# A change to a kernel

A Trainium2 kernel in raw Bass. Each change is traced through the code before it is run; then its result is given, and at the end why.

## The inputs

From the reference program:

~~~python
kernel_name = 'mk_vit_tower_postln_d1_tok_img1024_r4_00a3bc'
~~~

The reference program's inputs, by name, type and shape:

~~~text
x: float32 [64, 3, 96, 96]
L0_tok_W: float32 [256, 768]
L0_tok_b: float32 [256]
L0_tok_cls_token: float32 [1, 1, 256]
L0_tok_pos_embed: float32 [1, 37, 256]
L0_attn_Wq: float32 [256, 1024]
L0_attn_Wkv: float32 [256, 2048]
L0_attn_Wout: float32 [1024, 256]
L0_attn_b_out: float32 [256]
L0_attn_pos_emb: float32 [64, 64]
L0_ffn_router_w: float32 [256, 8]
L0_ffn_gate_w: float32 [8, 256, 256]
L0_ffn_up_w: float32 [8, 256, 256]
L0_ffn_down_w: float32 [8, 256, 256]
L0_ffn_shared_gate_w: float32 [256, 512]
L0_ffn_shared_up_w: float32 [256, 512]
L0_ffn_shared_down_w: float32 [512, 256]
~~~

## The kernel

This version passes the check below. Parts that the changes do not touch are left out, as marked.

~~~python
from contextlib import ExitStack
import concourse.bass as bass
from concourse import mybir
ALU = mybir.AluOpType
ACT = mybir.ActivationFunctionType
F32 = mybir.dt.float32
I16 = mybir.dt.int16
I32 = mybir.dt.int32
U32 = mybir.dt.uint32
AX_X = mybir.AxisListType.X
def vit_tower(nc, x, tok_w, tok_b, cls_token, pos_embed, wq, wkv, wout, b_out, cope_emb,
              router_w, gate_w, up_w, down_w, sh_gate_w, sh_up_w, sh_down_w, out):
    P = 128
    IMGS, CH, SIDE, _ = x.shape
    EMB, PD = tok_w.shape
    TOK = pos_embed.shape[1]
    PATCH = 16
    NPH = SIDE // PATCH
    KE = EMB // P
    KP = PD // P
    INNER = wq.shape[1]
    DH = cope_emb.shape[0]
    HEADS = INNER // DH
    FT = INNER // P
    NEXP, _, FF = gate_w.shape
    SH = sh_gate_w.shape[1] // FF
    TOPK = 2
    TPG = 3
    ROWS = TPG * TOK
    G = -(-IMGS // TPG)
    XR = TPG * CH * NPH
    NPAT = TPG * NPH * NPH
    SL = TOK + 2
    SLP = 48
    HB = HEADS // 2
# ... lines 36 to 40 left out
    REC = EMB + TOPK
    TOKENS = G * ROWS
    CAP = -(-G * ROWS // P) * P
    NT = (TOPK * G * ROWS - NEXP) // P + NEXP
    SLOTS = NEXP * CAP + NT * P
    assert NT % 4 == 2 and NEXP == 8 and SLOTS % P == 0 and G % 4 == 2
    assert TOK + 1 < 64 and FF == 256 and EMB == 256 and ROWS <= P
    with ExitStack() as ctx:
        def sb(name, shape, dt=F32):
            return ctx.enter_context(nc.sbuf_tensor(name, shape, dt))
        def sem(name):
            return ctx.enter_context(nc.semaphore(name))
# ... lines 53 to 65 left out
        ident = sb("ident", [P, P])
        same_img = sb("same_img", [P, TPG, TOK])
        own_img = sb("own_img", [P, TPG], I16)
        cope_bd = sb("cope_bd", [P, 2, SLP])
        posb = sb("posb", [P, KE, TOK])
        scan_keep = sb("scan_keep", [P, HEADS, SL])
        iota8 = sb("iota8", [P, NEXP])
        neg_half = sb("neg_half", [P, 1])
        x_sb = sb("x_sb", [XR, PATCH * SIDE])
        xp_sb = sb("xp_sb", [XR, NPH, PATCH * PATCH])
        patT = sb("patT", [P, 2, NPH, XR])
# ... lines 77 to 83 stand in the diff
        simS = sb("simS", [P, HEADS, TOK])
        gate = sb("gate", [P, HEADS, SL])
        u = sb("u", [P, HEADS, SL])
# ... lines 87 to 89 left out
        qpos = sb("qpos", [P, HEADS, TOK], I32)
# ... lines 91 to 99 left out
        attnT = sb("attnT", [P, HEADS, ROWS])
        oT = sb("oT", [P, FT, ROWS])
        res1 = sb("res1", [P, EMB])
        h1 = sb("h1", [P, EMB])
# ... lines 104 to 124 left out
        idf = sb("idf", [P, 1])
# ... lines 126 to 133 left out
        ones = sb("ones", [P, P])
        slot0 = sb("slot0", [P, NEXP])
        no_ids = sb("no_ids", [P, SLOTS // P], U32)
# ... lines 137 to 153 stand in the diff
        CHUNK = PER * P
        chunks = [(row, P, PER) for row in range(0, REAL - CHUNK + 1, CHUNK)]
        if REAL % CHUNK:
            chunks.append((REAL - REAL % CHUNK, REAL % CHUNK, 1))
        NCH = len(chunks)
        assert chunks[-1][1] <= P and chunks[-1][1] % 16 == 0 and REAL - chunks[-1][0] <= CHUNK
# ... lines 160 to 172 stand in the diff
            _, parts, per = chunks[c]
            return recs[c][:parts, :per * REC].rearrange("p (n e) -> p n e", e=REC)
        def y_of(c):
            _, parts, per = chunks[c]
            return ys[c][:parts, :TOPK * per * EMB].rearrange("p (j n e) -> p j n e", j=TOPK, n=per)
        stc = sb("stc", [P, NCH, PER, 6])
        mvc = sb("mvc", [P, NCH, PER, 2])
        vec = sb("vec", [P, NCH, PER])
# ... lines 181 to 187 stand in the diff
        ps_g = ctx.enter_context(nc.psum_tensor("ps_g", [P, 2, 512], F32))
        ps_t = ctx.enter_context(nc.psum_tensor("ps_t", [P, 2, 512], F32))
        ps_e = ctx.enter_context(nc.psum_tensor("ps_e", [P, 2, 512], F32))
# ... lines 191 to 199 left out
        zeroed = sem("zeroed")
        consts = sem("consts")
# ... lines 202 to 211 left out
        qk_sb = sem("qk_sb")
        sim_done = sem("sim_done")
# ... lines 214 to 217 left out
        sim_first = sem("sim_first")
# ... lines 219 to 230 left out
        at_sb = sem("at_sb")
        o_done = sem("o_done")
        ot_sb = sem("ot_sb")
        proj_done = sem("proj_done")
# ... lines 235 to 254 left out
        h1_stored = sem("h1_stored")
        rec_stored = sem("rec_stored")
        ids_stored = sem("ids_stored")
        ids_left = sem("ids_left")
# ... lines 259 to 268 stand in the diff
        tile_gu = sem("tile_gu")
        tile_tanh = sem("tile_tanh")
# ... lines 271 to 274 left out
        tile_y_sb = sem("tile_y_sb")
        tile_stored = [sem(f"tile_stored_{i}") for i in range(4)]
        x_last = sem("x_last")
        recs_in = sem("recs_in")
        rec_end_in = sem("rec_end_in")
        y_in = [sem(f"y_in_{i}") for i in range(NCH)]
# ... lines 281 to 290 left out
        dve_ffn = sem("dve_ffn")
        DVE_ATTN = 17
# ... lines 293 to 305 stand in the diff
            eng.nop(nofuse=True)
        block = ctx.enter_context(nc.Block())
        @block.sync
        def _(sp):
            def load_x(g, row):
                if not first(g):
                    sp.wait_ge(xp_ready, g)
# ... lines 313 to 320 stand in the diff
            sp.dma_start(w_nat[:, :, :], tok_w.rearrange("(t p) d -> p t d", p=P)).then_inc(w_tok, 16)
            load_x(0, 0)
# ... lines 323 to 325 left out
            for h in range(2):
                sp.dma_start(cope_nat[DH * h:DH * h + DH, :], cope_emb).then_inc(w_small, 16)
# ... lines 328 to 347 left out
            sp.wait_ge(consts, N_CONSTS)
            sp.dma_start(ids_d.rearrange("(p n) o -> p (n o)", p=P), no_ids[:, :]).then_inc(ids_zeroed, 16)
# ... lines 350 to 357 left out
            sp.dma_start(x_sb[one:, :], x_rows[(IMGS - TPG) * one:(IMGS - 1) * one, :]).then_inc(x_in, 16)
            for g in range(G - 4, G):
# ... lines 360 to 394 stand in the diff
                             by_token[:, row:row + parts * per, :].rearrange("j (p n) e -> p j (n e)", n=per)
                             ).then_inc(y_in[c], 16)
            for c, (row, parts, per) in enumerate(chunks):
                sp.wait_ge(out_ready, c + 1)
# ... lines 399 to 410 stand in the diff
            nc.gpsimd.memset(same_img[:], 1.0).then_inc(consts, 1)
            nc.gpsimd.memset(neg_half[:], -0.5).then_inc(consts, 1)
            nc.gpsimd.iota(iota8[:], pattern=[[1, NEXP]], base=0, channel_multiplier=0,
                           allow_small_or_imprecise_dtypes=True).then_inc(consts, 1)
            nc.gpsimd.memset(ones[:], 1.0).then_inc(consts, 1)
# ... lines 416 to 425 stand in the diff
                                    pattern=[[-TOK, TPG], [0, TOK]], channel_multiplier=1).then_inc(consts, 1)
# ... lines 427 to 433 stand in the diff
            def regroup(g):
                pool.wait_ge(x_in, g * 16 + 16)
                if not first(g):
                    pool.wait_ge(xt_done, g * 2)
                apart(pool)
# ... lines 439 to 441 left out
            def stage1(g):
# ... lines 443 to 445 left out
                nc.gpsimd.tensor_tensor(htok[:ROWS], htok[:ROWS], bout_b[:ROWS], ALU.add).then_inc(htok_ready, 1)
# ... lines 447 to 449 left out
            def scatter(f):
                pool.wait_ge(slots_ready, f + 1)
                apart(pool)
                for j in range(TOPK):
                    nc.gpsimd.indirect_dma_start(
                        ids_d[:, :], bass.IndirectOffsetOnAxis(ap=slotu[:ROWS, j:j + 1], axis=0),
                        ids[:ROWS, j:j + 1], None).then_inc(ids_stored, 16)
            def numbers_left(f):
                if not first(f):
                    pool.wait_ge(ids_stored, f * 16 * TOPK)
                apart(pool)
                pool.nop().then_inc(ids_left, 1)
# ... lines 462 to 473 left out
            with pool.Fori(2, G - 1) as t:
                middle(t)
            middle(G - 1)
# ... lines 477 to 526 stand in the diff
                nc.gpsimd.tensor_tensor(rsc2[:parts, c, :per], vec[:parts, c, :per],
                                        neg_half[:parts].to_broadcast([parts, per]), ALU.pow).then_inc(rstd2, 1)
                pool.wait_ge(rstd2, c + 1)
                nc.gpsimd.tensor_tensor(shift2[:parts, c, :per], neg_mean[:parts, c, :per], rsc2[:parts, c, :per],
                                        ALU.mult).then_inc(shift_ready, 1)
        @block.tensor
        def _(pe):
# ... lines 534 to 553 left out
            def qk(g, s):
# ... lines 555 to 562 left out
                bank = [ps_t[:, 1], ps_g[:, 0], ps_g[:, 1], ps_t[:, 0]][s]
                w = wq_sb if s < 2 else wkv_sb
                for f in range(4):
                    c = (4 * (s % 2) + f) * P
                    for k in range(KE):
                        mm = nc.tensor.matmul(bank[:, f * ROWS:(f + 1) * ROWS], w[:, k, c:c + P],
# ... lines 569 to 580 stand in the diff
                    pe.wait_ge(sum_read, g)
                bank = [ps_acc, ps_g[:, 1]][s]
# ... lines 583 to 604 left out
            def attend(g, ahead):
                if ahead is not None:
                    pe.wait_ge(sim_sb, ahead * 2 + 2)
                pe.wait_ge(attn_ready, g + 1)
                for s in range(4):
                    bank = (ps_g[:, s] if s < 2 else ps_t[:, s - 2])
                    for i in range(4):
                        mm = nc.tensor.transpose(bank[:ROWS, i * ROWS:(i + 1) * ROWS], attn[:ROWS, 4 * s + i],
                                                 ident[:ROWS, :ROWS])
# ... lines 614 to 628 stand in the diff
                for f in range(FT):
                    if f % 4 == 0:
                        pe.wait_ge(ot_sb, g * 2 + f // 4 + 1)
                    mm = nc.tensor.matmul(ps_s[:ROWS, :EMB], oT[:, f], wout_sb[:, f, :],
                                          start=(f == 0), stop=(f == FT - 1))
                mm.then_inc(proj_done, 1)
            def ffn(f, after, ahead):
# ... lines 636 to 687 left out
            pe.wait_ge(consts, N_CONSTS)
            for s, bank in enumerate([ps_g[:, 0], ps_g[:, 1], ps_t[:, 0]]):
                for j in range(2):
                    for m in range(KE):
                        mm = nc.tensor.transpose(bank[:, j * EMB + m * P:j * EMB + m * P + P],
                                                 w_nat[:, m, (2 * s + j) * P:(2 * s + j + 1) * P], ident[:])
                mm.then_inc(setup_t, 1)
            pe.wait_ge(w_small, 80)
            for m in range(KE):
                mm = nc.tensor.transpose(ps_t[:, 1, m * (TOK + 2):(m + 1) * (TOK + 2)],
                                         pe_nat[:, m * P:(m + 1) * P], ident[:TOK + 2, :TOK + 2])
# ... lines 699 to 705 stand in the diff
                if not first(t):
                    attend(t - 1, t)
                cope_tables(t)
                if ahead is not None:
                    patches(ahead)
                if first(t):
# ... lines 712 to 737 left out
            def transpose_x(t, turn, b):
                pe.wait_ge(tile_x[b], turn * 16 + 16)
# ... lines 740 to 742 left out
                mm.then_inc(tile_xt, 1)
            def experts(four):
                named = nc.tensor.value_load(tile_experts[0:1, bass.ds(four, 1)], min_val=0,
                                             max_val=NEXP ** AT_ONCE - 1)
# ... lines 747 to 757 left out
            def tile(turn, b, ahead, e, e_ahead):
# ... lines 759 to 763 left out
                if ahead >= 3:
                    transpose_x(t + 3, turn + (b + 3) // 4, (b + 3) % 4)
                if ahead >= 2:
                    gate_up_tile(t + 2, i, e_ahead)
                pe.wait_ge(tile_hidt_sb, t + 1)
                for k in range(KE):
                    mm = nc.tensor.matmul(ps_e[:, i, :EMB], hidT[:, i, k],
# ... lines 771 to 778 stand in the diff
            of = experts(0)
            gate_up_tile(0, 0, of[0])
            transpose_x(2, 0, 2)
            gate_up_tile(1, 1, of[1])
            with pe.Fori(0, NT // 4 - 1) as four:
                of = experts(four)
                for b in range(4):
                    tile(four, b, 3, of[b], of[b + 2])
# ... lines 787 to 791 left out
        def _(act):
            def embed(g):
                for half, bank in enumerate([ps_s, ps_acc]):
                    act.wait_ge(xt_done, g * 2 + half + 1)
                    nc.scalar.copy(patT[:, half], bank[:, :NPH * XR].rearrange("p (c n) -> p c n", n=XR)
                                   ).then_inc(xt_sb, 1)
            def qk(g, s):
                bank = [ps_t[:, 1], ps_g[:, 0], ps_g[:, 1], ps_t[:, 0]][s]
                act.wait_ge(qk_done, g * 4 + s + 1)
# ... lines 801 to 819 stand in the diff
                act.wait_ge(tanh_sb, g + 1)
                nc.scalar.activation(gate[:ROWS, :, 1:1 + TOK], th[:ROWS], ACT.Copy, bias=0.5, scale=-0.5
# ... lines 822 to 831 left out
            def h_by_tokens(g):
# ... lines 833 to 835 left out
                nc.scalar.copy(htok[:ROWS], ps_t[:ROWS, 1, :EMB]).then_inc(ht_sb, 1)
# ... lines 837 to 840 left out
            def attend(g):
                for s in range(2):
                    act.wait_ge(o_done, g * 2 + s + 1)
                    nc.scalar.copy(oT[:, 4 * s:4 * s + 4],
                                   ps_e[:, s, :4 * ROWS].rearrange("p (f r) -> p f r", f=4)).then_inc(ot_sb, 1)
# ... lines 846 to 852 left out
            def ffn(f, ahead):
# ... lines 854 to 864 left out
                for i in range(NFF):
                    act.wait_ge(hidt_done, f * NFF + i + 1)
                    nc.scalar.copy(hidT[:, i % 2, :, :ROWS],
                                   [ps_t[:, 0], ps_s][i][:, :KE * ROWS].rearrange("p (k r) -> p k r", k=KE)
                                   ).then_inc(hidt_sb, 1)
                if ahead is not None:
                    for part in range(1, 4):
                        qk(ahead, part)
            act.wait_ge(setup_t, 3)
# ... lines 874 to 880 stand in the diff
                score(t)
                if not first(t):
                    spread(t - 1)
                score_tanh(t)
                if not first(t):
# ... lines 886 to 913 left out
            def x_in_sbuf(t, i):
                act.wait_ge(tile_xt, t + 1)
                nc.scalar.copy(xgT[:, i], x_banks[i][:, :EMB].rearrange("p (k r) -> p k r", k=KE)
                               ).then_inc(tile_xt_sb, 1)
            def tanh_tile(t, i):
                act.wait_ge(tile_gu, t + 1)
                nc.scalar.activation(thg[:, i], ps_g[:, i, :FF], ACT.Tanh, scale=0.5).then_inc(tile_tanh, 1)
# ... lines 921 to 946 left out
        def _(dve):
            class Steps:
                def __init__(self, sem, per):
                    self.sem, self.per, self.n = sem, per, 0
                def did(self, ins):
                    ins.then_inc(self.sem, 1)
                    self.n += 1
                def settle(self, g):
                    dve.wait_ge(self.sem, g * self.per + self.n)
# ... lines 956 to 962 left out
            def embed(g):
                dve.wait_ge(emb_done, g + 1)
                for m in range(KE):
                    src = ps_t[:, 0, m * NPAT:(m + 1) * NPAT].rearrange("p (c b r) -> p c b r", c=NPH, b=TPG)
                    dst = hT[:, m, :, 1:].rearrange("p b (r c) -> p c b r", c=NPH)
                    pos = posb[:, m, 1:].rearrange("p (r c) -> p c r", c=NPH).unsqueeze(2).to_broadcast(
                        [P, NPH, TPG, NPH])
                    V.tensor_tensor(dst, src, pos, ALU.add).then_inc(hT_ready, 1)
            table = ps_e[:ROWS, :, :HB * SLP].rearrange("p s (h a) -> p s h a", a=SLP)
# ... lines 972 to 981 stand in the diff
                        ins = V.copy_predicated(dst, own, src[:, :, :, b * TOK:(b + 1) * TOK])
                        if b < TPG - 1:
# ... lines 984 to 987 left out
            def cope(g, part):
# ... lines 989 to 996 left out
                if part == 3:
                    A.settle(g)
                    V.tensor_tensor(flat(q), flat(u), flat(dE), ALU.subtract).then_inc(q_ready, 1)
# ... lines 1000 to 1026 left out
                if part == 7:
# ... lines 1028 to 1032 left out
                    V.tensor_tensor(lg[:ROWS], nb[:ROWS], mx[:ROWS].unsqueeze(2).to_broadcast([ROWS, HEADS, TOK]),
                                    ALU.subtract).then_inc(logits, 1)
                    A.end()
            def attention(g):
                keep = same_img[:ROWS].rearrange("p b j -> p (b j)").unsqueeze(1).to_broadcast([ROWS, 4, ROWS])
                for s in range(4):
                    bank = (ps_g[:, s] if s < 2 else ps_t[:, s - 2])
                    dve.wait_ge(at_done, g * 4 + s + 1)
                    V.tensor_tensor(attnT[:ROWS, 4 * s:4 * s + 4],
                                    bank[:ROWS, :4 * ROWS].rearrange("p (h r) -> p h r", h=4), keep, ALU.mult
                                    ).then_inc(at_sb, 1)
            def softmax_norm(g):
# ... lines 1045 to 1049 left out
                V.tensor_tensor(lg[:ROWS], ex[:ROWS], rden[:ROWS].unsqueeze(2).to_broadcast([ROWS, HEADS, TOK]),
                                ALU.mult).then_inc(weights, 1)
            def norm1(g):
                dve.wait_ge(proj_done, g + 1)
                dve.wait_ge(htok_ready, g + 1)
                V.tensor_tensor(res1[:ROWS], ps_s[:ROWS, :EMB], htok[:ROWS], ALU.add).then_inc(res1_done, 1)
                dve.wait_ge(res1_done, g + 1)
                S.did(V.bn_stats(st1[:ROWS], res1[:ROWS]))
                S.settle(g)
                apart(dve)
                S.did(V.bn_aggr(mv1[:ROWS], st1[:ROWS]))
# ... lines 1061 to 1067 stand in the diff
                                ).then_inc(h1_ready, 1)
                S.end()
            def router(f, part):
                if part == 0:
                    dve.wait_ge(rout_done, f + 1)
                    F.did(V.tensor_reduce(rmax[:ROWS], ps_s[:ROWS, :NEXP], AX_X, ALU.max))
# ... lines 1074 to 1076 left out
                if part == 1:
# ... lines 1078 to 1093 left out
                    V.tensor_tensor(chosen[:ROWS], c1[:ROWS], c2[:ROWS], ALU.add).then_inc(chosen_ready, 1)
            def hidden_sum(f):
                dve.wait_ge(rec_stored, f * 16 + 1)
                dve.wait_ge(ffn_done, f + 1)
                V.tensor_tensor(rec[:ROWS, :EMB], ps_acc[:ROWS, :EMB], h1[:ROWS], ALU.add).then_inc(sum_read, 1)
                dve.wait_ge(sum_read, f + 2)
                V.tensor_copy(rec[:ROWS, EMB:EMB + TOPK], top[:ROWS, :TOPK]).then_inc(rec_ready, 1)
# ... lines 1101 to 1115 left out
            def hidden(f, i):
# ... lines 1117 to 1121 left out
                V.scalar_tensor_tensor(hid[:ROWS, i % 2], sg[:ROWS, i % 2], 0.5, bank[:, FF:],
                                       ALU.mult, ALU.mult).then_inc(hid_ready, 1)
            def tiles():
                W = Steps(dve_tab, 0)
                dve.wait_ge(counted, 1)
                tiles_of, through, one8 = cnt[:, 0], cnt[:, 1], cnt[:, 2]
                W.did(V.tensor_scalar(tiles_of, ps_s[:, EMB:EMB + NEXP], (P - 1) / 2, 1.0 / P, ALU.add, ALU.mult))
                W.did(V.memset(one8, 1.0))
                W.settle(0)
                W.did(V.tensor_scalar(tiles_of, tiles_of, RNE, -RNE, ALU.add, ALU.add))
                W.settle(0)
# ... lines 1133 to 1155 stand in the diff
                    W.did(V.scalar_tensor_tensor(names[:], names[:], float(NEXP), of_place[n], ALU.mult, ALU.add))
# ... lines 1157 to 1163 stand in the diff
                    router(f, 1)
                    slots(f)
# ... lines 1166 to 1171 left out
                def part(n):
# ... lines 1173 to 1183 left out
            def middle(t):
# ... lines 1185 to 1188 left out
                for part in range(1, 4):
                    cope(t, part)
                norm1(t - 1)
                cope(t, 4)
                cope(t, 5)
# ... lines 1194 to 1200 stand in the diff
            for m in range(KE):
                V.tensor_scalar(posb[:, m, 1:], posT[:, m, 1:TOK], posT[:, m, TOK:TOK + 1], None, ALU.add
                                ).then_inc(tables, 1)
                V.tensor_tensor(hT[:, m, :, 0:1], posT[:, m, 0:1].unsqueeze(1).to_broadcast([P, TPG, 1]),
                                posT[:, m, TOK + 1:].unsqueeze(1).to_broadcast([P, TPG, 1]), ALU.add
                                ).then_inc(tables, 1)
            for h in range(2):
                part = slice(DH * h, DH * h + DH)
                V.tensor_copy(cope_bd[part, h, :SL], cope_nat[part, SL - 1::-1]).then_inc(tables, 1)
            dve.wait_ge(consts, N_CONSTS)
# ... lines 1211 to 1227 left out
            ffn(G - 2, G - 1)
            softmax_norm(G - 1)
# ... lines 1230 to 1235 stand in the diff
                                       ).then_inc(dve_tile, 1)
                dve.wait_ge(dve_tile, t + 1)
                V.scalar_tensor_tensor(hid[:, i], sg[:, i], 0.5, ps_g[:, i, FF:], ALU.mult, ALU.mult
# ... lines 1239 to 1255 stand in the diff
            L = Steps(dve_last, 0)
            def last_pass(c):
                _, parts, per = chunks[c]
                r, y = rec_of(c), y_of(c)
                dve.wait_ge(y_in[c], 16)
                for j in range(TOPK):
                    for n in range(per):
# ... lines 1263 to 1273 left out
                V.tensor_scalar(vec[:parts, c, :per], mvc[:parts, c, :per, 1], EPS, None, ALU.add).then_inc(var2, 1)
                V.tensor_scalar(neg_mean[:parts, c, :per], mvc[:parts, c, :per, 0], -1.0, None, ALU.mult
                                ).then_inc(var2, 1)
            dve.wait_ge(recs_in, 16 * (NCH - 1))
            dve.wait_ge(rec_end_in, 16)
# ... lines 1279 to 1302 left out
~~~

## The check

Each version is built for the chip and then run in the instruction-level simulator with its race detector on. The run must end, and the outputs must be finite and agree with the reference within bounds. A version can fail by a data race, a semaphore race, a deadlock, NaN or inf, wrong values, a read of memory that it has not written, or a refusal by the build. The simulator fills memory that was never written with NaN and refuses most reads of bytes that still belong to an earlier tile.

## Change 1, to the kernel above

~~~diff
--- before.py
+++ after.py
@@ -77,7 +77,6 @@
         hT = sb("hT", [P, KE, TPG, TOK])
         htok = sb("htok", [P, EMB])
         qT = sb("qT", [P, FT, ROWS])
-        qBD = sb("qBD", [P, FT, 2, ROWS])
         kT = sb("kT", [P, FT, ROWS])
         v_sb = sb("v_sb", [P, INNER])
         th = sb("th", [P, HEADS, TOK])
@@ -137,17 +136,23 @@
         tile_no = sb("tile_no", [P, NT])
         past = sb("past", [P, NT, NEXP])
         cnt = sb("cnt", [P, 3, NEXP])
-        tl = sb("tl", [P, 3, NT])
+        past_p = sb("past_p", [P, NEXP])
+        tile_p = sb("tile_p", [P, 1])
+        rows_f = sb("rows_f", [P, 2])
+        tile_rows = sb("tile_rows", [P, 1], U32)
+        tl = sb("tl", [P, NT])
         AT_ONCE = 6
         names = sb("names", [P, NT // 4])
         tile_experts = sb("tile_experts", [P, NT // 4], I32)
-        tile_slot = sb("tile_slot", [P, NT], I32)
-        ids_in = sb("ids_in", [P, 4], U32)
-        ids_t = sb("ids_t", [P, 4], U32)
-        ids_y = sb("ids_y", [P, 4], U32)
+        lists = sb("lists", [P, P], U32)
+        lists_f = sb("lists_f", [P, P])
+        second = sb("second", [P, NT])
+        ids_x = sb("ids_x", [P, NT], U32)
+        ids_y = sb("ids_y", [P, NT], U32)
         spare = attnT[:].rearrange("p h r -> p (h r)")
         xgT = spare[:, :4 * P].rearrange("p (i k r) -> p i k r", i=2, k=KE)
-        y_sb = spare[:, 4 * P:4 * P + 2 * EMB].rearrange("p (i e) -> p i e", i=2)
+        YB = 4
+        y_sb = spare[:, 4 * P:4 * P + YB * EMB].rearrange("p (i e) -> p i e", i=YB)
         xg = attn[:].rearrange("p h b j -> p (h b j)")[:, :4 * EMB].rearrange("p (b e) -> p b e", b=4)
         REAL = IMGS * TOK
         PER = 2
@@ -160,13 +165,14 @@
         def slots_in(t, flat_as, size):
             flat = t[:].rearrange(flat_as)
             return [flat[:, n * size:(n + 1) * size] for n in range(flat.shape[1] // size)]
+        y_more = sb("y_more", [P, TOPK * PER * EMB])
         recs = (slots_in(wq_sb, "p k n -> p (k n)", PER * REC) + slots_in(wout_sb, "p f e -> p (f e)", PER * REC)
                 + slots_in(tokT, "p c e -> p (c e)", PER * REC) + slots_in(qT, "p f r -> p (f r)", PER * REC)
                 + slots_in(kT, "p f r -> p (f r)", PER * REC))
         ys = (slots_in(wkv_sb, "p k n -> p (k n)", TOPK * PER * EMB)
               + slots_in(sgu_sb, "p s k j f -> p (s k j f)", TOPK * PER * EMB)
               + slots_in(sdown_sb, "p f e -> p (f e)", TOPK * PER * EMB)
-              + slots_in(qBD, "p f o r -> p (f o r)", TOPK * PER * EMB)
+              + [y_more[:]]
               + slots_in(v_sb, "p n -> p n", TOPK * PER * EMB) + slots_in(oT, "p f r -> p (f r)", TOPK * EMB))
         assert len(recs) >= NCH and len(ys) >= NCH
         def rec_of(c):
@@ -181,7 +187,7 @@
         neg_mean = sb("neg_mean", [P, NCH, PER])
         rsc2 = sb("rsc2", [P, NCH, PER])
         shift2 = sb("shift2", [P, NCH, PER])
-        h1_d = nc.dram_tensor("h1_d", [TOPK * TOKENS, EMB], F32, kind="Internal").ap()
+        h1_d = nc.dram_tensor("h1_d", [TOKENS, EMB], F32, kind="Internal").ap()
         rec_d = nc.dram_tensor("rec_d", [TOKENS, REC], F32, kind="Internal").ap()
         ids_d = nc.dram_tensor("ids_d", [SLOTS, 1], U32, kind="Internal").ap()
         y_d = nc.dram_tensor("y_d", [TOPK * TOKENS, EMB], F32, kind="Internal").ap()
@@ -259,10 +265,13 @@
         ids_zeroed = sem("ids_zeroed")
         counted = sem("counted")
         tiles_ready = sem("tiles_ready")
-        ids_taken = sem("ids_taken")
-        ids_kept = sem("ids_kept")
+        tiles_named = sem("tiles_named")
+        lists_in = sem("lists_in")
+        lists_num = sem("lists_num")
+        lists_t = sem("lists_t")
+        ids_split = sem("ids_split")
+        ids_ready = sem("ids_ready")
         xg_zeroed = sem("xg_zeroed")
-        tile_ids = [sem(f"tile_ids_{i}") for i in range(4)]
         tile_x = [sem(f"tile_x_{i}") for i in range(4)]
         tile_xt = sem("tile_xt")
         tile_xt_sb = sem("tile_xt_sb")
@@ -293,13 +302,15 @@
         DVE_SOFT = 4
         DVE_FFN = 18
         NFF = SH
-        N_CONSTS = 17
+        N_CONSTS = 18
         def first(g):
             return isinstance(g, int) and g == 0
         x_rows = x.rearrange("b c (r i) w -> (b c r) (i w)", i=PATCH)
         out_rows = out.rearrange("b t e -> (b t) e")
-        def split(t, a0, a1):
-            return t[:ROWS, :, a0:a1].rearrange("p (k h) a -> p k h a", h=4)
+        def heads_of(k):
+            return simS[:ROWS, HB * k:HB * k + HB].rearrange("p (f o) a -> p o f a", o=2)
+        def scores_of(k):
+            return [ps_g, ps_t][k][:ROWS, :, :4 * ROWS].rearrange("p o (f r) -> p o f r", f=4)
         def halves(t, a0, a1):
             return t[:ROWS, :, a0:a1].rearrange("p (k h) a -> p k h a", h=HB)
         def apart(eng):
@@ -313,8 +324,7 @@
                 sp.dma_start(x_sb[:, :], x_rows[bass.ds(row, XR), :]).then_inc(x_in, 16)
             def store_rows(g, row):
                 sp.wait_ge(h1_ready, g + 1)
-                for j in range(TOPK):
-                    sp.dma_start(h1_d[bass.ds(row + j * TOKENS, ROWS), :], h1[:ROWS]).then_inc(h1_stored, 16)
+                sp.dma_start(h1_d[bass.ds(row, ROWS), :], h1[:ROWS]).then_inc(h1_stored, 16)
             def store_rec(g, row):
                 sp.wait_ge(rec_ready, g + 1)
                 sp.dma_start(rec_d[bass.ds(row, ROWS), :], rec[:ROWS]).then_inc(rec_stored, 16)
@@ -360,35 +370,7 @@
                 store_rows(g, g * ROWS)
                 if g < G - 1:
                     store_rec(g, g * ROWS)
-            def load_ids(t, b):
-                slot = nc.sync.value_load(tile_slot[0:1, bass.ds(t, 1)], min_val=0, max_val=SLOTS - P)
-                sp.dma_start(ids_in[:, b:b + 1], ids_d[bass.ds(slot, P), :]).then_inc(tile_ids[b], 16)
-            def load_rec(c, landed):
-                row, parts, per = chunks[c]
-                sp.dma_start(recs[c][:parts, :per * REC],
-                             rec_d[row:row + parts * per, :].rearrange("(p n) e -> p (n e)", n=per)
-                             ).then_inc(landed, 16)
-            sp.wait_ge(proj_done, G)
-            sp.wait_ge(rec_stored, 16 * (G - 1) + 1)
-            for c in range(NCH - 1):
-                load_rec(c, recs_in)
-            sp.wait_ge(tiles_ready, 1)
-            sp.wait_ge(ids_stored, 16 * TOPK * G)
-            for t in range(4):
-                load_ids(t, t)
             store_rec(G - 1, (G - 1) * ROWS)
-            with sp.Fori(0, NT // 4 - 1) as four:
-                for b in range(4):
-                    t = four * 4 + b
-                    sp.wait_ge(ids_taken, t + 1)
-                    load_ids(t + 4, b)
-            for t in range(NT - 6, NT - 4):
-                sp.wait_ge(ids_taken, t + 1)
-                load_ids(t + 4, t % 4)
-            sp.wait_ge(rec_stored, 16 * G + 1)
-            load_rec(NCH - 1, rec_end_in)
-            for b in range(4):
-                sp.wait_ge(tile_stored[b], 16 * -(-(NT - b) // 4))
             by_token = y_d.rearrange("(j n) e -> j n e", j=TOPK)
             for c, (row, parts, per) in enumerate(chunks):
                 sp.dma_start(ys[c][:parts, :TOPK * per * EMB].rearrange("p (j e) -> p j e", j=TOPK),
@@ -399,12 +381,12 @@
                 sp.dma_start(out_rows[row:row + parts * per, :].rearrange("(p n) e -> p (n e)", n=per),
                              ys[c][:parts, :per * EMB]).then_inc(stored, 16)
             sp.wait_ge(stored, 16 * NCH)
-            sp.wait_ge(h1_stored, 16 * TOPK * G)
+            sp.wait_ge(h1_stored, 16 * G)
         N_W_FFN = 16 * (2 + 2 * KE)
         N_W_EXP = 16 * 3 * KE
         @block.gpsimd
         def _(pool):
-            for buf in (qBD, cope_bd, gate):
+            for buf in (cope_bd, gate):
                 nc.gpsimd.memset(buf[:], 0.0).then_inc(zeroed, 1)
             nc.gpsimd.memset(scan_keep[:], 1.0).then_inc(consts, 1)
             nc.gpsimd.memset(ident[:], 1.0).then_inc(consts, 1)
@@ -416,10 +398,11 @@
             nc.gpsimd.memset(earlier_than[:], 1.0).then_inc(consts, 1)
             nc.gpsimd.memset(earlier[:], 0.0).then_inc(consts, 1)
             nc.gpsimd.memset(no_ids[:], TOPK * TOKENS).then_inc(consts, 1)
-            for table, pattern, row in ((slot0, [[CAP, NEXP]], 0), (tile_no, [[1, NT]], 0), (idf, [[0, 1]], 1)):
+            for table, pattern, row in ((slot0, [[CAP, NEXP]], 0), (tile_no, [[1, NT]], 0), (idf, [[0, 1]], 1),
+                                        (tile_p, [[0, 1]], 1)):
                 nc.gpsimd.iota(table[:], pattern=pattern, base=0, channel_multiplier=row,
                                allow_small_or_imprecise_dtypes=True).then_inc(consts, 1)
-            pool.wait_ge(consts, 12)
+            pool.wait_ge(consts, 13)
             nc.gpsimd.affine_select(out=ident[:], in_=ident[:], compare_op=ALU.is_equal, fill=0.0, base=0,
                                     pattern=[[-1, P]], channel_multiplier=1).then_inc(consts, 1)
             nc.gpsimd.affine_select(out=same_img[:], in_=same_img[:], compare_op=ALU.is_ge, fill=0.0, base=0,
@@ -427,7 +410,7 @@
             nc.gpsimd.memset(scan_keep[:, :, SL - 1:SL], 0.0).then_inc(consts, 1)
             nc.gpsimd.affine_select(out=earlier_than[:], in_=earlier_than[:], compare_op=ALU.is_gt, fill=0.0, base=0,
                                     pattern=[[1, P]], channel_multiplier=-1).then_inc(consts, 1)
-            pool.wait_ge(consts, 16)
+            pool.wait_ge(consts, 17)
             nc.gpsimd.affine_select(out=same_img[:], in_=same_img[:], compare_op=ALU.is_ge, fill=0.0,
                                     base=TOK - 1, pattern=[[TOK, TPG], [0, TOK]],
                                     channel_multiplier=-1).then_inc(consts, 1)
@@ -477,50 +460,39 @@
             norm(G - 1, var1, ve1, rs1, rstd1)
             numbers_left(G - 1)
             scatter(G - 1)
-            LAST_ID = TOPK * TOKENS - 1
-            def gather_x(t, turn, b):
-                pool.wait_ge(tile_ids[b], turn * 16 + 16)
+            def gather_x(t, b):
+                nc.gpsimd.indirect_dma_start(xg[:, b], None, h1_d[:, :],
+                                             bass.IndirectOffsetOnAxis(ap=ids_x[:, t:t + 1], axis=0),
+                                             bounds_check=TOKENS - 1, oob_is_err=False).then_inc(tile_x[b], 16)
+            def gather_next(t, b):
+                pool.wait_ge(tile_xt, t - 3)
                 apart(pool)
-                nc.gpsimd.tensor_copy(ids_t[:, b:b + 1], ids_in[:, b:b + 1]).then_inc(ids_taken, 1)
-                pool.wait_ge(ids_taken, t + 1)
-                apart(pool)
-                nc.gpsimd.indirect_dma_start(xg[:, b], None, h1_d[:, :],
-                                             bass.IndirectOffsetOnAxis(ap=ids_t[:, b:b + 1], axis=0),
-                                             bounds_check=LAST_ID, oob_is_err=False).then_inc(tile_x[b], 16)
-            def keep_ids(t, turn, b):
-                pool.wait_ge(tile_x[b], turn * 16 + 16)
-                if not first(turn):
-                    pool.wait_ge(tile_stored[b], turn * 16)
-                apart(pool)
-                nc.gpsimd.tensor_copy(ids_y[:, b:b + 1], ids_t[:, b:b + 1]).then_inc(ids_kept, 1)
-                pool.wait_ge(ids_kept, t + 1)
+                gather_x(t, b)
             def scatter_y(t, b):
                 pool.wait_ge(tile_y_sb, t + 1)
                 apart(pool)
-                nc.gpsimd.indirect_dma_start(y_d[:, :], bass.IndirectOffsetOnAxis(ap=ids_y[:, b:b + 1], axis=0),
-                                             y_sb[:, b % 2], None, bounds_check=LAST_ID, oob_is_err=False
+                nc.gpsimd.indirect_dma_start(y_d[:, :], bass.IndirectOffsetOnAxis(ap=ids_y[:, t:t + 1], axis=0),
+                                             y_sb[:, b], None, bounds_check=TOPK * TOKENS - 1, oob_is_err=False
                                              ).then_inc(tile_stored[b], 16)
-            pool.wait_ge(h1_stored, 16 * TOPK * G)
+            pool.wait_ge(tiles_ready, 1)
+            pool.wait_ge(ids_stored, 16 * TOPK * G)
+            nc.gpsimd.indirect_dma_start(lists[:NT, :], None, ids_d.rearrange("(n p) o -> n (p o)", p=P),
+                                         bass.IndirectOffsetOnAxis(ap=tile_rows[:NT, :], axis=0)
+                                         ).then_inc(lists_in, 16)
             nc.gpsimd.memset(xg[:], 0.0).then_inc(xg_zeroed, 1)
+            pool.wait_ge(lists_in, 16)
+            nc.gpsimd.tensor_copy(lists_f[:NT, :], lists[:NT, :]).then_inc(lists_num, 1)
+            pool.wait_ge(h1_stored, 16 * G)
             pool.wait_ge(xg_zeroed, 1)
-            def ahead(t, turn, b):
-                keep_ids(t, turn, b)
-                pool.wait_ge(tile_xt, t + 1)
-                gather_x(t + 4, turn + 1, b)
+            pool.wait_ge(ids_ready, 2)
+            apart(pool)
             for t in range(4):
-                gather_x(t, 0, t)
-            for t in range(2):
-                ahead(t, 0, t)
-            for t in range(4):
-                ahead(t + 2, (t + 2) // 4, (t + 2) % 4)
-                scatter_y(t, t)
-            with pool.Fori(1, NT // 4 - 1) as four:
-                for b in range(4):
-                    ahead(four * 4 + b + 2, four + (b + 2) // 4, (b + 2) % 4)
-                    scatter_y(four * 4 + b, b)
-            for t in range(NT - 6, NT):
-                if t + 2 < NT:
-                    keep_ids(t + 2, (t + 2) // 4, (t + 2) % 4)
+                gather_x(t, t)
+            for t in range(4, 6):
+                gather_next(t, t % 4)
+            for t in range(NT):
+                if t + 6 < NT:
+                    gather_next(t + 6, (t + 2) % 4)
                 scatter_y(t, t % 4)
             for c, (_, parts, per) in enumerate(chunks):
                 pool.wait_ge(var2, 2 * c + 2)
@@ -569,12 +541,13 @@
                                               hT[:, k], start=(k == 0), stop=(k == KE - 1))
                 mm.then_inc(qk_done, 1)
             def score(g):
-                for s, banks in enumerate([ps_g, ps_t]):
-                    pe.wait_ge(qk_sb, g * 4 + 3 + s)
-                    for i in range(HB):
-                        h = HB * s + i
-                        mm = nc.tensor.matmul(banks[:ROWS, i // 4, i % 4 * ROWS:(i % 4 + 1) * ROWS],
-                                              qBD[:, h // 2, h % 2], kT[:, h // 2], start=True, stop=True)
+                for k in range(2):
+                    pe.wait_ge(qk_sb, g * 4 + 3 + k)
+                    for f in range(4 * k, 4 * k + 4):
+                        for odd in range(2):
+                            part = slice(odd * DH, odd * DH + DH)
+                            mm = nc.tensor.matmul([ps_g, ps_t][k][:ROWS, odd, f % 4 * ROWS:(f % 4 + 1) * ROWS],
+                                                  qT[part, f], kT[part, f], start=True, stop=True)
                     mm.then_inc(sim_done, 1)
             def v_part(g, s):
                 if s == 0 and not first(g):
@@ -614,15 +587,14 @@
                     mm.then_inc(at_done, 1)
                 pe.wait_ge(v_ready, g * 2 + 2)
                 for half in range(2):
-                    for odd in range(2):
-                        for h in range(HB * half + odd, HB * (half + 1), 2):
-                            if odd == 0 and h % 4 == 0:
-                                pe.wait_ge(at_sb, g * 4 + h // 4 + 1)
-                            f = h // 2
-                            mm = nc.tensor.matmul(ps_e[odd * DH:odd * DH + DH, half,
-                                                       f % 4 * ROWS:(f % 4 + 1) * ROWS],
-                                                  v_sb[:ROWS, h * DH:h * DH + DH], attnT[:ROWS, h],
-                                                  start=True, stop=True)
+                    for h in range(HB * half, HB * (half + 1)):
+                        if h % 4 == 0:
+                            pe.wait_ge(at_sb, g * 4 + h // 4 + 1)
+                        f, odd = h // 2, h % 2
+                        mm = nc.tensor.matmul(ps_e[odd * DH:odd * DH + DH, half,
+                                                   f % 4 * ROWS:(f % 4 + 1) * ROWS],
+                                              v_sb[:ROWS, h * DH:h * DH + DH], attnT[:ROWS, h],
+                                              start=True, stop=True)
                     mm.then_inc(o_done, 1)
                 if first(g):
                     pe.wait_ge(w_o, 32)
@@ -699,7 +671,7 @@
             mm.then_inc(setup_t, 1)
             pe.wait_ge(setup_sb, 3)
             pe.wait_ge(tables, 8)
-            pe.wait_ge(zeroed, 3)
+            pe.wait_ge(zeroed, 2)
             def before(t, ahead):
                 score(t)
                 v_part(t, 0)
@@ -771,8 +743,10 @@
                                           down_sb[:, bass.ds(e, 1), k].rearrange("p o f -> p (o f)"),
                                           start=(k == 0), stop=(k == KE - 1))
                 mm.then_inc(tile_y, 1)
+            pe.wait_ge(lists_num, 1)
+            nc.tensor.transpose(ps_e[:, 1, :NT], lists_f[:NT, :], ident[:NT, :NT]).then_inc(lists_t, 1)
             pe.wait_ge(w_exp, N_W_EXP)
-            pe.wait_ge(tiles_ready, 1)
+            pe.wait_ge(tiles_named, 1)
             transpose_x(0, 0, 0)
             pe.wait_ge(sum_read, G + 1)
             transpose_x(1, 0, 1)
@@ -801,19 +775,15 @@
                 src = bank[:, :4 * ROWS].rearrange("p (f r) -> p f r", f=4)
                 if s < 2:
                     fs = slice(4 * s, 4 * s + 4)
-                    nc.scalar.copy(qBD[:DH, fs, 0], src[:DH])
-                    nc.scalar.copy(qBD[DH:, fs, 1], src[DH:])
                     nc.scalar.copy(qT[:, fs], src).then_inc(qk_sb, 1)
                 else:
                     nc.scalar.copy(kT[:, 4 * (s - 2):4 * (s - 2) + 4], src).then_inc(qk_sb, 1)
             def score(g):
-                for s, banks in enumerate([ps_g, ps_t]):
-                    act.wait_ge(sim_done, g * 2 + s + 1)
+                for k in range(2):
+                    act.wait_ge(sim_done, g * 2 + k + 1)
                     if not first(g):
                         act.wait_ge(logits, g)
-                    nc.scalar.copy(split(simS, 0, TOK)[:, 2 * s:2 * s + 2],
-                                   banks[:ROWS, :, :4 * ROWS].rearrange("p k (h r) -> p k h r", h=4)[:, :, :, :TOK]
-                                   ).then_inc(sim_first, 1)
+                    nc.scalar.copy(heads_of(k), scores_of(k)[:, :, :, :TOK]).then_inc(sim_first, 1)
             def score_tanh(g):
                 act.wait_ge(sim_sb, g * 2 + 2)
                 nc.scalar.activation(th[:ROWS], simS[:ROWS], ACT.Tanh, scale=0.5 * SCALE).then_inc(tanh_sb, 1)
@@ -874,7 +844,6 @@
             for s, bank in enumerate([ps_g[:, 0], ps_g[:, 1], ps_t[:, 0]]):
                 nc.scalar.copy(tokT[:, 2 * s:2 * s + 2], bank.rearrange("p (j e) -> p j e", j=2)
                                ).then_inc(setup_sb, 1)
-            act.wait_ge(zeroed, 3)
             def before(t, ahead):
                 if not first(t):
                     softmax_exp(t - 1)
@@ -972,10 +941,9 @@
             def flat(t):
                 return t[:ROWS].rearrange("p h a -> p (h a)")
             def scores(g):
-                for s, banks in enumerate([ps_g, ps_t]):
-                    dve.wait_ge(sim_first, g * 2 + s + 1)
-                    src = banks[:ROWS, :, :4 * ROWS].rearrange("p k (h r) -> p k h r", h=4)
-                    dst = split(simS, 0, TOK)[:, 2 * s:2 * s + 2]
+                for k in range(2):
+                    dve.wait_ge(sim_first, g * 2 + k + 1)
+                    src, dst = scores_of(k), heads_of(k)
                     for b in range(1, TPG):
                         apart(dve)
                         own = own_img[:ROWS, b:b + 1].unsqueeze(2).unsqueeze(3).to_broadcast([ROWS, 2, 4, TOK])
@@ -1061,7 +1029,7 @@
                 S.settle(g)
                 V.tensor_scalar(ve1[:ROWS], mv1[:ROWS, 1:2], EPS, None, ALU.add).then_inc(var1, 1)
                 if not first(g):
-                    dve.wait_ge(h1_stored, g * 16 * TOPK)
+                    dve.wait_ge(h1_stored, g * 16)
                     dve.wait_ge(h1t_done, g)
                 dve.wait_ge(rstd1, g + 1)
                 V.tensor_scalar(h1[:ROWS], res1[:ROWS], mv1[:ROWS, 0:1], rs1[:ROWS], ALU.subtract, ALU.mult
@@ -1133,23 +1101,18 @@
                 W.did(V.tensor_tensor_scan(through, one8, tiles_of, 0.0, ALU.mult, ALU.add))
                 W.settle(0)
                 by_tile = [P, NT, NEXP]
+                W.did(V.tensor_scalar(one8, tiles_of, -1.0, float(CAP // P), ALU.mult, ALU.add))
                 W.did(V.tensor_tensor(past[:], tile_no[:].unsqueeze(2).to_broadcast(by_tile),
                                       through.unsqueeze(1).to_broadcast(by_tile), ALU.is_ge))
                 W.settle(0)
-                W.did(V.tensor_reduce(tl[:, 0], past[:], AX_X, ALU.add))
+                W.did(V.scalar_tensor_tensor(past_p[:], through, tile_p[:], one8, ALU.is_le, ALU.mult))
+                W.did(V.tensor_reduce(tl[:], past[:], AX_X, ALU.add))
                 W.settle(0)
-                W.did(V.tensor_tensor(past[:], past[:], tiles_of.unsqueeze(1).to_broadcast(by_tile), ALU.mult))
+                W.did(V.tensor_reduce(rows_f[:, 0:1], past_p[:], AX_X, ALU.add))
+                W.did(V.tensor_scalar(tl[:], tl[:], float(NEXP - 1), None, ALU.min))
                 W.settle(0)
-                W.did(V.tensor_reduce(tl[:, 1], past[:], AX_X, ALU.add))
-                W.settle(0)
-                W.did(V.tensor_tensor(tl[:, 1], tile_no[:], tl[:, 1], ALU.subtract))
-                W.did(V.tensor_scalar(tl[:, 2], tl[:, 0], float(CAP), None, ALU.mult))
-                W.settle(0)
-                W.did(V.scalar_tensor_tensor(tl[:, 2], tl[:, 1], float(P), tl[:, 2], ALU.mult, ALU.add))
-                W.did(V.tensor_scalar(tl[:, 0], tl[:, 0], float(NEXP - 1), None, ALU.min))
-                W.settle(0)
-                W.did(V.tensor_copy(tile_slot[:], tl[:, 2]))
-                of_place = [tl[:, 0, n:n + NT - AT_ONCE + 1:4] for n in range(AT_ONCE)]
+                V.tensor_tensor(tile_rows[:], rows_f[:, 0:1], tile_p[:], ALU.add).then_inc(tiles_ready, 1)
+                of_place = [tl[:, n:n + NT - AT_ONCE + 1:4] for n in range(AT_ONCE)]
                 W.did(V.tensor_copy(names[:], of_place[-1]))
                 for n in range(AT_ONCE - 2, -1, -1):
                     W.settle(0)
@@ -1157,7 +1120,14 @@
                 W.settle(0)
                 W.did(V.tensor_copy(tile_experts[:], names[:]))
                 W.settle(0)
-                V.nop().then_inc(tiles_ready, 1)
+                V.nop().then_inc(tiles_named, 1)
+            def split_ids():
+                dve.wait_ge(lists_t, 1)
+                V.tensor_scalar(second[:], ps_e[:, 1, :NT], float(TOKENS), -float(TOKENS), ALU.is_ge, ALU.mult
+                                ).then_inc(ids_split, 1)
+                V.tensor_copy(ids_y[:], ps_e[:, 1, :NT]).then_inc(ids_ready, 1)
+                dve.wait_ge(ids_split, 1)
+                V.tensor_tensor(ids_x[:], ps_e[:, 1, :NT], second[:], ALU.add).then_inc(ids_ready, 1)
             def ffn(f, g):
                 if isinstance(f, int) and f == G - 1:
                     router(f, 0)
@@ -1194,7 +1164,7 @@
             for free in (sum_read, rec_stored):
                 dve.nop().then_inc(free, 1)
             dve.wait_ge(setup_t, 4)
-            dve.wait_ge(zeroed, 3)
+            dve.wait_ge(zeroed, 2)
             V.tensor_copy(posT[:], ps_t[:, 1, :KE * (TOK + 2)].rearrange("p (m t) -> p m t", m=KE)
                           ).then_inc(tables, 1)
             dve.wait_ge(tables, 1)
@@ -1230,6 +1200,7 @@
             attention(G - 1)
             norm1(G - 1)
             ffn(G - 1, None)
+            split_ids()
             def hidden_tile(t, i):
                 dve.wait_ge(tile_tanh, t + 1)
                 V.scalar_tensor_tensor(sg[:, i], thg[:, i], 1.0, ps_g[:, i, :FF], ALU.add, ALU.mult
@@ -1239,17 +1210,17 @@
                                        ).then_inc(tile_hid, 1)
             def y_tile(t, turn, b):
                 if turn is not None:
-                    dve.wait_ge(tile_stored[(b + 2) % 4], turn * 16)
+                    dve.wait_ge(tile_stored[b], turn * 16)
                 dve.wait_ge(tile_y, t + 1)
-                V.tensor_copy(y_sb[:, b % 2], ps_e[:, b % 2, :EMB]).then_inc(tile_y_sb, 1)
+                V.tensor_copy(y_sb[:, b], ps_e[:, b % 2, :EMB]).then_inc(tile_y_sb, 1)
             hidden_tile(0, 0)
             for t in range(4):
                 hidden_tile(t + 1, (t + 1) % 2)
-                y_tile(t, 1 if t >= 2 else None, t)
+                y_tile(t, None, t)
             with dve.Fori(1, NT // 4) as four:
                 for b in range(4):
                     hidden_tile(four * 4 + b + 1, (b + 1) % 2)
-                    y_tile(four * 4 + b, four + b // 2, b)
+                    y_tile(four * 4 + b, four, b)
             hidden_tile(NT - 1, 1)
             y_tile(NT - 2, NT // 4, 0)
             y_tile(NT - 1, NT // 4, 1)
~~~

### Trace

1. The diff, in order.
- Hunk 1: `qBD` is dropped.
- Hunk 2: adds `past_p`, `tile_p`, `rows_f`, `tile_rows`, `lists`, `lists_f`, `second`, `ids_x`; `ids_y` widens from `[P, 4]` to `[P, NT]`; `tl` becomes two-dimensional and `y_sb` grows from 2 to 4 slots in `spare` (`attnT`).
- Hunk 3: `y_more` replaces `qBD` in `ys`.
- Hunk 4: `h1_d` shrinks to `[TOKENS, EMB]`.
- Hunk 5: new semaphores; `ids_taken`, `ids_kept` and `tile_ids` go.
- Hunk 6: `N_CONSTS` becomes 18; adds `heads_of` and `scores_of`.
- Hunks 7-9, SP: one store of `h1` per group; id loads, `load_rec`, its calls and the `tile_stored` waits go.
- Pool: memsets, constants, one gather of id lists, an unrolled tile loop.
- PE: `score` on 64-row operands, `attend` loop order, a transpose of `lists_f`.
- ACT: `qBD` copies and the `zeroed` wait go; score copy reshaped.
- DVE: `scores`, `tiles`, `split_ids`, `y_tile`, and counts for `h1_stored` and `zeroed`.

2. Constants. Does `N_CONSTS = 18` match? One iota over `tile_p` is added, and the mid waits move 12 to 13 and 16 to 17. All rise by one. `zeroed` now gets two increments, from `cope_bd` and `gate`, and its waits ask for 2. Closed.

3. ACT loses `act.wait_ge(zeroed, 3)` but still writes `gate`. Can that write meet the memset? It follows `tanh_sb`, after `sim_sb`, after `sim_done`, and PE reaches `score` only after `pe.wait_ge(zeroed, 2)`. Closed by that wait.

4. PE `score`. For k=0, `qT[0:64, f]` and `kT[0:64, f]` write `ps_g[:, 0]`, while the halves at 64 write `ps_g[:, 1]`. These are two row tiles that may run together. The Trainium skill's PSUM page says different row tiles may not access one bank at the same time; here each row tile keeps its own bank. Head 2f+odd lands at `[odd, f % 4]`, and `heads_of` reads `(f o)` as `o f`. The indices agree.

5. `attend`. Alternating `odd` writes partitions 0-63 and 64-127 of one bank, with all contraction rows from `[:ROWS]`. These are column tiles on disjoint quadrants with `start=True, stop=True` each, and no accumulation spans instructions. For half 0, waits on `at_sb` fall at h=0 and h=4; for half 1 at h=8 and h=12. Closed.

6. `tiles`. Row p must be p plus, for each expert already passed, CAP/P minus its tile count. `one8` is rewritten as `CAP // P - tiles_of` after the scan has settled. `past_p` is `(through <= tile_p) * one8`, its sum goes to `rows_f`, and `tile_p` is added. For p past the total the row becomes `NEXP*CAP/P + (p - total)`, below SLOTS/P for p < NT. `past_p`, `tl` and `rows_f` each have a settle before their readers. Closed.

7. Id lists. Pool waits `tiles_ready` and all `ids_stored`, gathers NT rows into `lists`, waits 16 on `lists_in`, and copies them to `lists_f`. PE waits `lists_num`, and the transpose writes `ps_e[:, 1, :NT]`. DVE waits `lists_t` and reads PSUM with one PSUM operand per instruction, `second` being in SBUF. Could tile 1's down matmul overwrite that bank first? It needs `tile_hidt_sb`, which needs `hidden_tile`, and the tile gathers wait `ids_ready` 2. Closed there. An empty id is 2*TOKENS; `ids_x` makes it TOKENS, above the bound TOKENS-1, so it is skipped.

8. Tile ring. `gather_next(4, 0)` waits `tile_xt` 1, the transpose of tile 0. A middle one, t=10, waits 7, the transpose of tile 6, slot 2, matching 10 % 4. `y_tile` at t=4 waits `tile_stored[0]` 16, and t=NT-1 (slot 1) waits NT//4 turns. `ids_y` is never rewritten, so scatters still in flight keep their indices. The ring holds.

9. SP tail. After the change the lines are `store_rec(G - 1, (G - 1) * ROWS)`, then `by_token = ...`, then at once `sp.dma_start(ys[c]..., by_token[:, row:...])`. Between those lines nothing is left out. The removed block held `sp.wait_ge(tile_stored[b], 16 * -(-(NT - b) // 4))` for all four b. What now orders the read of `y_d` after `scatter_y`? SP's last wait before the loads is `sp.wait_ge(rec_ready, G)` inside `store_rec`, from `hidden_sum(G - 1)` on DVE. That is part of `ffn(G - 1, None)`, before `split_ids`.

10. The writer side: Pool's first `scatter_y(0, 0)` waits `tile_y_sb` 1, which DVE posts in `y_tile(0)`, after `split_ids` and `hidden_tile`. SP never waits on it, and Pool's printed scatter path waits on nothing posted by SP's `y_d` loads (`y_in`). So read and writes of `y_d` are unordered in both directions. SP is free to load before any expert tile has run, and then gets unwritten DRAM. The Trainium skill's DMA page says nothing orders DMAs across the 16 engines, and that the issuer must wait on the first DMA's semaphore. Here none is waited.

11. Do the destinations `ys[c]` conflict too? `wkv_sb`, `sgu_sb`, `sdown_sb`, `v_sb` and `oT` were last read by PE before `ffn_done` G, on the printed uses, and `rec_ready` follows that. `y_more` is new. The finding is confined to `y_d`.

12. `load_rec` is also gone, with the increments of `recs_in` (NCH-1 loads) and `rec_end_in`. DVE still has `dve.wait_ge(recs_in, 16 * (NCH - 1))` and `dve.wait_ge(rec_end_in, 16)`. `load_rec` was local to the SP function, and its calls alone supplied the full counts. On the printed lines these waits are never met. DVE would stop before `last_pass`, and SP at `out_ready`. That is a hang, but only after all tiles have been scattered.

13. `h1_stored`: one DMA per group, so the waits become `16 * G` and `g * 16`. Consistent. The `proj_done` wait that went with the block guarded only the `recs` loads.

14. Ranking. Two faults hold on every schedule: the `y_d` loads unordered with the scatters, and the waits on `recs_in` and `rec_end_in` that nothing raises. The loads are issued before the tiles and meet the first scatter well before DVE reaches the dead wait. The NaN that these loads may carry has no consumer before that wait. The forecast is a data race on `y_d` reported first, with the hang as the next candidate.

Verdict before the run: it fails with a data race (chance of passing: 3 in 100).

### Result

The version produced NaN or inf.

~~~text
NonfiniteError: y_d has 131072 nan elements, 100%
~~~

## Trying a fix

Steps 9, 10 and 12 found it. The message's 131072 NaN elements are one full chunk of `y_d`: P * TOPK * PER * EMB = 128 * 2 * 2 * 256, loaded before any scatter. The repair restores the four `tile_stored` waits and both groups of `load_rec` calls.

~~~diff
--- before.py
+++ after.py
@@ -371,5 +371,18 @@
                 if g < G - 1:
                     store_rec(g, g * ROWS)
+            def load_rec(c, landed):
+                row, parts, per = chunks[c]
+                sp.dma_start(recs[c][:parts, :per * REC],
+                             rec_d[row:row + parts * per, :].rearrange("(p n) e -> p (n e)", n=per)
+                             ).then_inc(landed, 16)
+            sp.wait_ge(proj_done, G)
+            sp.wait_ge(rec_stored, 16 * (G - 1) + 1)
+            for c in range(NCH - 1):
+                load_rec(c, recs_in)
             store_rec(G - 1, (G - 1) * ROWS)
+            sp.wait_ge(rec_stored, 16 * G + 1)
+            load_rec(NCH - 1, rec_end_in)
+            for b in range(4):
+                sp.wait_ge(tile_stored[b], 16 * -(-(NT - b) // 4))
             by_token = y_d.rearrange("(j n) e -> j n e", j=TOPK)
             for c, (row, parts, per) in enumerate(chunks):
~~~

Every scatter has landed before SP reads `y_d`, because Pool issues ceil((NT - b) / 4) scatters on slot b, the count each wait asks for. `recs_in` and `rec_end_in` reach their full counts, and `proj_done` guards the destinations as before. No wait of Pool or DVE on the printed tile path needs SP's later loads. What remains is a second fault in the new id lists or the four-slot `y_sb` ring, hidden until now. Chance of passing: 87 in 100.

The patched version passed the check.

The pass confirms that the restored block is enough in the simulator; the patched version was not run on a chip. It cures the fault: the order is real, and the id lists, the single `h1` store and the four-slot `y_sb` stay. No wanted overlap is lost, since the `y_d` loads need the scatters' data. The `tile_stored` waits and the `load_rec` calls were tested together, so neither is proven alone.

## Why change 1 failed

The deciding rule is the Trainium skill's DMA page: a DMA that reads what an earlier one wrote must wait on its completion semaphore. Before the change, the four `tile_stored` waits did this on SP. The check's own rule that unwritten memory is NaN made the early load visible. A second rule governs the other loss: a wait needs someone to raise its semaphore, and the `load_rec` calls did so for `recs_in` and `rec_end_in`. A chip would be exposed to both: stale rows from `y_d`, and DVE stopped at those waits.

The trace in hindsight. Steps 9 and 10 reached the place and even said that SP "gets unwritten DRAM". Step 14 went wrong in its forecast of "a data race on `y_d` reported first". It is true that no engine computes with the loaded values before the dead wait. The forecast assumed that NaN is noticed only there, while the failure is reported against `y_d` itself.

The printed order showed which was likely to come first, though nothing enforces it. The load waits on `rec_ready`, while a scatter must still pass `split_ids`, the gathers, `tile_y` and `y_tile`. With no write yet done, the read meets NaN before there is a second access to race with. The missing order of step 10 is real, but it is not what was met first.

Step 12's second fault, the lost increments of `recs_in` and `rec_end_in`, is absent from the patched version, whose restored `load_rec` calls supply them. No run reached that hang.

To carry over. When a change deletes a block on a DMA queue, list the waits and increments deleted with it. If a DRAM read then precedes every write of its float buffer, as here with the F32 `y_d`, expect the NaN of unwritten memory before a race report.
